# Decoder layer: LoRA attention, cross-context mixing, top-2 mixture-of-experts feed-forward

A Trainium2 kernel in raw Bass, and a series of changes to it. Each change is traced through the code, then its result is given.

The first half is a software pipeline over the NB batches: `pipeline` calls each engine's `body` with the next batch being projected, the current one in attention, the previous one in mixing and normalisation, and the one before that in routing. The tensor engine writes scores, projections and transposes into PSUM banks such as `S`, `PV` and `M`; the scalar and vector engines empty them, the GpSimd engine clears rows, helps with the GELU and scatters routed rows, and the sync engine issues most of the loads and stores. The second half walks TILES tiles of 256 routed rows through one expert each and scatters the results, and a final loop combines the two expert outputs per token and normalises them. Ordering between engines is by explicit semaphores: each producer increments a count on completion and each consumer waits for the value that belongs to its batch, group or tile. The helper `wait` emits nothing when its threshold is a Python integer of 0 or less.

## The inputs

The reference program's inputs, by name, type and shape:

~~~text
x: float32 [16, 256, 256]
ctx_1024: float32 [16, 120, 256]
L0_attn_Wq: float32 [256, 256]
L0_attn_bq: float32 [256]
L0_attn_Aq: float32 [8, 256]
L0_attn_Bq: float32 [256, 8]
L0_attn_Wk: float32 [256, 256]
L0_attn_bk: float32 [256]
L0_attn_Ak: float32 [8, 256]
L0_attn_Bk: float32 [256, 8]
L0_attn_Wv: float32 [256, 256]
L0_attn_bv: float32 [256]
L0_attn_Av: float32 [8, 256]
L0_attn_Bv: float32 [256, 8]
L0_attn_Wo: float32 [256, 256]
L0_attn_bo: float32 [256]
L0_attn_Ao: float32 [8, 256]
L0_attn_Bo: float32 [256, 8]
L0_ffn_Wg: float32 [256, 8]
L0_ffn_W1: float32 [8, 256, 1024]
L0_ffn_W2: float32 [8, 1024, 256]
~~~

## The kernel

This version passes the check below. Parts that the changes do not touch are left out, as marked.

~~~python
import concourse.bass as bass
from concourse import mybir
from contextlib import ExitStack
class Chain:
    def __init__(self, eng, sem, piece, steps):
        self.eng, self.sem, self.base, self.steps, self.n = eng, sem, piece * steps, steps, 0
    def __call__(self, ins, wait=None):
        self.n += 1
        assert self.n <= self.steps
        ins.then_inc(self.sem, 1)
        if wait:
            wait(self.eng, (self.sem, self.base + self.n))
        else:
            self.eng.wait_ge(self.sem, self.base + self.n)
    def end(self):
        assert self.n == self.steps, (self.n, self.steps)
class Stages:
    def __init__(self, i, batches):
        self.next = 0 <= i + 1 < batches
        self.cur = 0 <= i < batches
        self.post = 0 <= i - 1 < batches
        self.gate = 0 <= i - 2 < batches
def decoder_layer(nc, x, xT, ctx, ctxT, WqT, WkT, WvT, WoT, Aq, Ak, Av, Ao, BqT, BkT, BvT, BoT,
# ... lines 24 to 26 left out
    ALU, ACT, AX = mybir.AluOpType, mybir.ActivationFunctionType, mybir.AxisListType
    ds = bass.ds
    P = 128
    NB, T, C = x.shape
    S2 = ctx.shape[1]
    R = Aq.shape[0]
    LORA = 2.0
    D = 16
    H = C // D
    KC, TC = C // P, T // P
    HG = 4
    G = H // HG
    HR = P // HG
    MROW = 4 * D
    KROWS = MROW + 2
    E, F = W1.shape[0], W1.shape[2]
    FC = F // P
    N = NB * T
    NT = N // P
    ET = 256
    ETC = ET // P
    CAP = N + ET
    TILES = (2 * N + E * (ET - 1)) // ET
    ROW = C + 2
    DROP = 2 * N
    EPS = 1e-5
    XS, WS = 4.0, 16.0
    EXP_MASK, EXP_ONE = 0x7F800000, 1 << 23
    CUM = 288
    ROOT_BITS = 0x5F3759DF
    GELU_A, GELU_C = 0.044715, 0.7978845608028654
# ... lines 58 to 62 left out
    q_parts = nc.dram_tensor("q_parts", [H, 3, D, T], F32, kind="Internal").ap()
    k_parts = nc.dram_tensor("k_parts", [H, 2, D, T], F32, kind="Internal").ap()
    x2_rows = nc.dram_tensor("x2_rows", [N, C], F32, kind="Internal").ap()
    sent = nc.dram_tensor("sent", [E * CAP, ROW], F32, kind="Internal").ap()
    mixed = nc.dram_tensor("mixed", [2 * N, C], F32, kind="Internal").ap()
# ... lines 68 to 70 left out
    with es:
        def sem(name):
            return es.enter_context(nc.semaphore(name))
        def pb(name):
            return es.enter_context(nc.psum_tensor(name, [P, 512], F32))
# ... lines 76 to 181 left out
        S = [pb(f"S{i}") for i in range(2)]
        ST = [pb(f"ST{i}") for i in range(2)]
        PV = [pb(f"PV{i}") for i in range(2)]
        M = [pb(f"M{i}") for i in range(2)]
        HB = [S[0], S[1], ST[0], ST[1]]
        YB, XB = PV, M[0]
# ... lines 188 to 271 left out
        FOLDS = 4
        CHOICE_STEPS, SEAT_STEPS, TABLE_STEPS = 6, 5, 14
        NEWTON = 3
        NORM_STEPS = 2 + 2 + 3 * NEWTON + 1
        FIN_STEPS = 2 + NORM_STEPS
        block = es.enter_context(nc.Block())
        def wait(eng, s, value):
            if not isinstance(value, int) or value > 0:
                eng.wait_ge(s, value)
        def pipeline(eng, body):
            for i in range(-1, 3):
                body(i, Stages(i, NB))
            with eng.Fori(0, NB - 4, 1) as n:
                body(n + 3, Stages(3, NB))
            for i in range(NB - 1, NB + 2):
                body(i, Stages(i, NB))
        def wait_apart(eng, *waits):
            values = [(s, v if isinstance(v, int) else eng.to_reg(v)) for s, v in waits]
            eng.wait_ge(const_ready, 1)
            for s, value in values:
                wait(eng, s, value)
        def at(v, n):
            return v[n] if isinstance(n, int) else v[ds(n, 1)][0]
        def min_of(n):
            return min(n, NB) if isinstance(n, int) else n
        def scored(i, g, st):
            return (i, g + 1, st.cur) if g < G - 1 else (i + 1, 0, st.next)
        @block.sync
        def _(sp):
# ... lines 301 to 325 left out
            def body(i, st):
                b = i + 1
                if st.next:
                    wait(sp, v_proj, b)
                    sp.dma_start(xT_sb[:, :, :], at(x_ch, b)).then_inc(xT_loaded, 16)
                if st.post:
                    wait(sp, xo_done, i - 1)
                    sp.dma_start(cT[:, :, :], at(ctx_ch, i - 1)).then_inc(cT_loaded, 16)
                    sp.dma_start(cr[:, :], at(ctx, i - 1)).then_inc(cr_loaded, 16)
                for g in range(G):
                    if st.next and g < KC:
                        wait_apart(sp, (qk_low, KC * b + g + 1), *((slot_loaded[gg], 64 * b) for gg in (2 * g, 2 * g + 1)))
                        heads = slice(g * P // D, (g + 1) * P // D)
                        for scratch, s, src in ((q_parts, 0, 0), (q_parts, 1, 1), (q_parts, 2, 0),
                                                (k_parts, 0, 2), (k_parts, 1, 3)):
                            sp.dma_start(scratch[heads, s], part[:, src, :].bitcast(F32)).then_inc(part_sent[g], 16)
                    if g == 0 and (st.gate or st.post):
                        wait(sp, x2_ready, min_of(i - 1))
                    if g == 0 and st.post:
                        sp.dma_start(x1[:, :, :], at(x_tok, i - 1)).then_inc(x_loaded, 16)
                    if g == 0 and st.gate:
                        x2_v = x2_rows.rearrange("(b c p) n -> b p c n", p=P, c=TC)
                        sp.dma_start(at(x2_v, i - 2), x2[:, :, 0:C]).then_inc(x2_stored, 16)
                    if st.next:
                        wait_apart(sp, (part_sent[g // 2], 80 * (b + 1)), (st_done, H * i + HG * (g + 1)))
                        hd = slice(g * HG, (g + 1) * HG)
                        for dst, row, src in ((qs, 0, q_rows[0:2 * D, hd]), (qs, 2 * D, q_rows[D:3 * D, hd]),
                                              (ks, 0, k_rows[:, hd]), (ks, 2 * D, k_rows[:, hd])):
                            sp.dma_start(dst[row:row + 2 * D, g, :, :].bitcast(F32), src).then_inc(slot_loaded[g], 16)
            pipeline(sp, body)
            def load_tile(t):
                row = sp.value_load(tab[0:1, 1, t:t + 1] if isinstance(t, int) else tab[0:1, 1, ds(t, 1)],
                                    min_val=0, max_val=E * CAP - ET)
                sp.dma_start(xt[:, :, :], sent[ds(row, ET), :].rearrange("(c p) n -> p c n", p=P)).then_inc(tile_loaded, 16)
            sp.wait_ge(table, TABLE_STEPS)
            sp.wait_ge(pad_sent, 16 * E)
            sp.wait_ge(rows_sent, 64 * NB)
            load_tile(0)
            with sp.Fori(0, TILES - 1, 1) as t:
                sp.wait_ge(turned, t + 1)
                sp.wait_ge(dest_chain, 3 * t + 1)
                load_tile(t + 1)
            sp.wait_ge(y_sent, 16 * ETC * TILES)
            sp.wait_ge(x2_stored, 16 * NB)
            fin_x = x2_rows.rearrange("(b c p) n -> b p c n", p=P, c=TC)
            fin_y = [mixed[k * N:(k + 1) * N, :].rearrange("(b c p) n -> b p c n", p=P, c=TC) for k in range(2)]
            out_v = out.rearrange("b (c p) n -> b p c n", p=P)
            def load_fin(n, q):
                b = n * 2 + q
                sp.dma_start(fx[q][:, :, :], at(fin_x, b)).then_inc(fin_loaded[q], 16)
                for k in range(2):
                    sp.dma_start(fy[q][:, k, :, :], at(fin_y[k], b)).then_inc(fin_loaded[q], 16)
            def store_fin(n, q):
                b = n * 2 + q
                sp.wait_ge(fin_ready, TC * (b + 1))
                sp.dma_start(at(out_v, b), fo[q][:, :, :]).then_inc(fin_stored[q], 16)
            load_fin(0, 0)
            load_fin(0, 1)
            with sp.Fori(0, NB // 2 - 1, 1) as n:
                for q in range(2):
                    store_fin(n, q)
                    load_fin(n + 1, q)
            for q in range(2):
                store_fin(NB // 2 - 1, q)
            for q in range(2):
                sp.wait_ge(fin_stored[q], 16 * NB // 2)
        @block.gpsimd
        def _(pool):
            g = nc.gpsimd
            g.memset(wo[:, :, :], 0.0)
            g.memset(ident[:, :], 0.0)
            g.memset(before[:, :], 1.0)
            g.memset(ones_sq[:, :], 1.0)
            g.memset(ones_2[:, :], 1.0)
            g.iota(iota_e[:, :], pattern=[[1, E]], base=0, channel_multiplier=0, allow_small_or_imprecise_dtypes=True)
            g.iota(count[:, :], pattern=[[CAP, E]], base=0, channel_multiplier=0, allow_small_or_imprecise_dtypes=True)
            g.iota(token[:, :], pattern=[[P, TC]], base=0, channel_multiplier=1, allow_small_or_imprecise_dtypes=True)
            g.memset(lora_ao[:, :, :], 0.0).then_inc(const_ready, 1)
            pool.wait_ge(const_ready, 1)
            g.affine_select(out=ident[:, :], in_=ident[:, :], compare_op=ALU.not_equal, fill=1.0,
                            base=0, pattern=[[-1, P]], channel_multiplier=1)
            g.affine_select(out=before[:, :], in_=before[:, :], compare_op=ALU.is_gt, fill=0.0,
                            base=0, pattern=[[1, P]], channel_multiplier=-1).then_inc(const_ready, 1)
            pool.wait_ge(low_done, 2 * E)
            pool.wait_ge(scale_done, E + 1)
            pool.wait_ge(fold_done, FOLDS)
            g.memset(ks[MROW:KROWS, :, :, :].bitcast(F32), 1.0).then_inc(rows_const, 1)
            pool.wait_ge(rows_const, 1)
            g.memset(va[:, :, :, D:HR], 1.0).then_inc(rows_const, 1)
            pool.wait_ge(rows_const, 2)
            def body(i, st):
                for gr in range(G):
                    if st.next:
                        wait_apart(pool, (st_done, H * i + HG * (gr + 1)))
                        g.memset(qs[MROW:KROWS, gr, :, :].bitcast(F32), 0.0).then_inc(mrow_zero, 1)
                        zeroed = [(mrow_zero, G * (i + 1) + gr + 1)]
                    else:
                        zeroed = []
                    if gr == 2 and st.post:
                        wait_apart(pool, (h_copied, i), *zeroed)
                        link = Chain(pool, gelu_in, i - 1, 3)
                        link(g.tensor_tensor(hu, hv, hv, ALU.mult), wait_apart)
                        link(g.tensor_scalar(hu, hu, GELU_A, 1.0, ALU.mult, ALU.add), wait_apart)
                        link(g.tensor_tensor(hu, hu, hv, ALU.mult), wait_apart)
                    if gr == 3 and st.post:
                        wait_apart(pool, (tanh_done, i), *zeroed)
                        link = Chain(pool, gelu_out, i - 1, 2)
                        link(g.tensor_scalar(hu, hu, 1.0, None, ALU.add), wait_apart)
                        link(g.tensor_tensor(hv, hu, hv, ALU.mult), wait_apart)
                    if gr == 3 and st.gate:
                        wait_apart(pool, (x2_ready, i - 1), (choice, CHOICE_STEPS * (i - 1)), (seat_chain, SEAT_STEPS * (i - 1)))
                        for k in range(2):
                            for c in range(TC):
                                g.indirect_dma_start(
                                    out=sent, out_offset=bass.IndirectOffsetOnAxis(seat_i[:, k, c:c + 1], 0),
                                    in_=x2[:, c, :], in_offset=None).then_inc(rows_sent, 16)
            pipeline(pool, body)
            pool.wait_ge(rows_sent, 64 * NB)
            g.memset(pad[:, :, :], 0.0).then_inc(post_const, 1)
            pool.wait_ge(post_const, 1)
            g.memset(pad[:, :, C:C + 1], float(DROP))
            g.memset(ones_e[:, :], 1.0)
            g.iota(fulls[:, :], pattern=[[ET, N // ET]], base=0, channel_multiplier=0, allow_small_or_imprecise_dtypes=True)
            g.iota(tau[:, :], pattern=[[1, TILES]], base=0, channel_multiplier=0,
                   allow_small_or_imprecise_dtypes=True).then_inc(post_const, 1)
            pool.wait_ge(table, TABLE_STEPS)
            pool.wait_ge(post_const, 2)
            for e in range(E):
                row = pool.value_load(cnt_i[0:1, e:e + 1], min_val=0, max_val=E * CAP - ET)
                pool.dma_start(sent[ds(row, ET), :].rearrange("(c p) n -> p c n", p=P), pad[:, :, :]).then_inc(pad_sent, 16)
            with pool.Fori(0, TILES, 1) as t:
                wait_apart(pool, (y_copied, t + 1), (dest_chain, 3 * t + 3))
                for c in range(ETC):
                    g.indirect_dma_start(
# ... lines 460 to 462 left out
        def _(act):
# ... lines 464 to 469 left out
            def body(i, st):
                b = i + 1
                for g in range(G):
                    sb_, sg, s_on = scored(i, g, st)
                    for j in range(HG):
                        if st.cur:
                            act.wait_ge(st_done, H * i + HG * g + j + 1)
                            wait(act, pv_done, G * i + g)
                            a.activation(pt[:, j, :], ST[j % 2][:, :], ACT.Exp).then_inc(exp_done, 1)
                        if j == 1 and g == 0 and st.gate:
                            act.wait_ge(ln2_stats, NORM_STEPS * (i - 1))
                            wait(act, x2_stored, 16 * (i - 2))
                            wait(act, rows_sent, 64 * (i - 2))
                            for c in range(TC):
                                last = a.activation(x2[:, c, 0:C], x1[:, c, :], ACT.Identity, bias=rstd[:, 1, c, 1:2],
                                                    scale=rstd[:, 1, c, 0:1])
                            last.then_inc(x2_ready, 1)
                        if j == 1 and g == 3 and st.post:
                            act.wait_ge(gelu_in, 3 * i)
                            a.activation(hu, hu, ACT.Tanh, scale=GELU_C).then_inc(tanh_done, 1)
                    if g < KC and st.next:
                        act.wait_ge(qk_proj, KC * b + g + 1)
                        wait(act, part_sent[1 - g], 80 * (b + g))
                        for n in range(2):
                            last = a.activation(part[:, 2 * n, :], M[0][:, n * T:(n + 1) * T], ACT.Identity,
                                                bias=bqk[:, n, g:g + 1])
                        last.then_inc(qk_high, 1)
                    if g == 2 and st.post:
                        act.wait_ge(ln1_stats, NORM_STEPS * i)
                        for c in range(TC):
                            last = a.activation(x1[:, c, :], x1[:, c, :], ACT.Identity, bias=rstd[:, 0, c, 1:2],
                                                scale=rstd[:, 0, c, 0:1])
                        last.then_inc(x1_ready, 1)
                        act.wait_ge(x1T_done, i)
                        a.activation(x1T[:, :, :].rearrange("p k t -> p (k t)"), M[0][:, :], ACT.Copy).then_inc(x1T_copied, 1)
                    if s_on:
                        act.wait_ge(mT_done, G * sb_ + sg + 1)
                        wait(act, mrow_set[sg - 1], 16 * (sb_ + 1) if sg else 16 * sb_)
                        a.activation(mT[:, :], M[1][0:2 * HG, 0:T], ACT.Copy).then_inc(mT_copied, 1)
                        act.wait_ge(mT_copied, G * sb_ + sg + 1)
                        act.dma_start(qs[MROW:KROWS, sg, :, :].bitcast(F32), mT[:, :]).then_inc(mrow_set[sg], 16)
                    if g == 1 and st.gate:
                        act.wait_ge(lg_done, i - 1)
                        wait(act, choice, CHOICE_STEPS * (i - 2))
                        a.activation(lg[:, :, :].rearrange("p c e -> p (c e)"), M[1][:, T:T + TC * E], ACT.Copy).then_inc(lg_copied, 1)
                    if g == 0 and st.gate:
                        act.wait_ge(x2T_done, i - 1)
                        a.activation(x2T[:, :, :].rearrange("p k t -> p (k t)"), M[1][:, :], ACT.Copy).then_inc(x2T_copied, 1)
                    if g == 2 and (st.post or st.gate):
                        act.wait_ge(mid_done, i)
                    if g == 2 and st.gate:
                        wait(act, seat_chain, SEAT_STEPS * (i - 2))
                        a.activation(cum[:, :, :].rearrange("p c e -> p (c e)"), M[1][:, CUM:CUM + 3 * E], ACT.Copy).then_inc(cum_copied, 1)
                    if g == 2 and st.post:
                        a.activation(hv, M[1][0:S2, 0:T], ACT.Copy).then_inc(h_copied, 1)
# ... lines 525 to 527 left out
            def turn(t):
                act.wait_ge(turned, t + 1)
                a.activation(xs[0][:, :, :].rearrange("p k t -> p (k t)"), XB[:, :], ACT.Copy, scale=XS).then_inc(xs_high_done, 1)
            def tile(t, more):
                for q in range(FC // 2):
                    act.wait_ge(up_done, FC // 2 * t + q + 1)
                    a.activation(hs[0][:, 2 * q:2 * q + 2, :].rearrange("p f t -> p (f t)"), HB[q][:, :], ACT.Relu).then_inc(hid_high, 1)
                if more:
                    turn(t + 1)
                act.wait_ge(down_done, t + 1)
                wait(act, y_sent, 16 * ETC * t)
                for c in range(ETC):
                    last = a.activation(ys[:, c, :], YB[c][:, 0:C], ACT.Copy)
                last.then_inc(y_copied, 1)
            turn(0)
            with act.Fori(0, TILES - 1, 1) as t:
                tile(t, True)
            tile(TILES - 1, False)
            def fin(n, q):
                act.wait_ge(fin_chain, FIN_STEPS * (2 * n + q + 1))
                wait(act, fin_stored[q], 16 * n)
                for c in range(TC):
                    a.activation(fo[q][:, c, :], fx[q][:, c, :], ACT.Identity, bias=frs[:, q, c, 1:2],
                                 scale=frs[:, q, c, 0:1]).then_inc(fin_ready, 1)
            with act.Fori(0, NB // 2, 1) as n:
                for q in range(2):
                    fin(n, q)
        @block.vector
        def _(dve):
            v = nc.vector
            dve.wait_ge(lora_loaded, 16 * 14)
            dve.wait_ge(wo_loaded, 16 * 6)
            for n, w_sb in enumerate((wq, wk, wv)):
                dve.wait_ge(lora_done, n + 1)
                flat = w_sb[:, :, :].rearrange("p k n -> p (k n)")
                last = v.scalar_tensor_tensor(flat, (S[0], S[1], ST[0])[n][:, :], LORA, flat, ALU.mult, ALU.add)
                if n:
                    last.then_inc(fold_done, 1)
                else:
                    link = Chain(dve, fold_chain, 0, 1)
                    link(last)
                    v.tensor_scalar(flat, flat, float(D) ** -0.5, None, ALU.mult)
# ... lines 570 to 575 left out
            for e in range(E):
                dve.wait_ge(stage_loaded[e % 2], 32 * (e // 2 + 1))
                v.tensor_reduce(absmax[:, :], stage[e % 2][:, :, :], AX.X, ALU.max, apply_absolute_value=True).then_inc(absmax_done, 1)
                link = Chain(dve, diag_chain, e, 1)
                dve.wait_ge(absmax_turned, e + 1)
                link(v.tensor_reduce(peak[:, :], M[0][0:2, 0:P], AX.X, ALU.max))
                v.tensor_scalar(diag[:, :], ident[0:2, 0:2], peak[:, 0:1], None, ALU.mult).then_inc(diag_done, 1)
                dve.wait_ge(peak_spread, e + 1)
                link = Chain(dve, scale_chain, e, 2)
# ... lines 585 to 605 left out
            def norm_stats(eng_sem, piece, z, which):
                link = Chain(dve, eng_sem, piece, NORM_STEPS)
                for c in range(TC):
                    last = v.bn_stats(bn[:, which, c, :], z[:, c, :])
                link(last, wait_apart)
                for c in range(TC):
                    last = v.bn_aggr(mv[:, which, c, :], bn[:, which, c, :])
                link(last)
                scale_and_shift(link, mv[:, which], rstd[:, which], root[:, which])
                link.end()
            def body(i, st):
                b = i + 1
                for g in range(G):
                    sb_, sg, s_on = scored(i, g, st)
                    if s_on:
                        for j in range(HG):
                            dve.wait_ge(s_done, H * sb_ + HG * sg + j + 1)
                            v.tensor_reduce(mx[:, :, j], S[j % 2][:, :].rearrange("p (c t) -> p c t", c=TC), AX.X,
                                            ALU.max, negate=True).then_inc(max_done, 1)
                        dve.wait_ge(max_done, H * sb_ + HG * (sg + 1))
                        wait(dve, mT_done, G * sb_ + sg)
                        link = Chain(dve, msplit, G * sb_ + sg, 2)
                        link(v.tensor_copy(mm[:, :, 0:HG], mx[:, :, :]))
                        v.tensor_tensor(mm[:, :, HG:2 * HG], mx[:, :, :], mm[:, :, 0:HG].bitcast(F32), ALU.subtract).then_inc(msplit, 1)
                    if g < KC and st.next:
                        dve.wait_ge(qk_high, KC * b + g + 1)
# ... lines 632 to 636 left out
                        dve.wait_ge(v_proj, b + 1)
                        wait(dve, pv_done, G * b)
                        for c in range(TC):
                            last = v.tensor_tensor(va[:, c, :, 0:D], M[0][:, c * C:(c + 1) * C].rearrange("p (h d) -> p h d", d=D),
                                                   bv_all[:, :].rearrange("p (h d) -> p h d", d=D), ALU.add)
                        last.then_inc(v_ready, 1)
                    if g % 2 and st.cur:
                        wait_apart(dve, (pv_done, G * i + g + 1), (o_done, i))
                        pair = on[:, g - 1:g + 1, :].rearrange("p g t -> p (g t)")
                        v.stream_shuffle(pair, PV[g // 2][:, :], [r + D if r < D else r for r in range(HR)]).then_inc(den_ready, 1)
                        dve.wait_ge(den_ready, 4 * i + g)
                        v.reciprocal(pair, pair).then_inc(den_ready, 1)
                        dve.wait_ge(den_ready, 4 * i + g + 1)
                        v.tensor_tensor(pair, PV[g // 2][:, :], pair, ALU.mult).then_inc(norm_done, 1)
                    if g == 1 and st.gate:
                        dve.wait_ge(lg_copied, i - 1)
                        c0 = ds((i - 2) * TC, TC) if not isinstance(i, int) else slice((i - 2) * TC, (i - 1) * TC)
                        wait(dve, rows_sent, 64 * (i - 2))
                        link = Chain(dve, choice, i - 2, CHOICE_STEPS)
                        v.tensor_copy(logits[:, c0, :], lg[:, :, :])
                        for c in range(TC):
                            last = v.max(lg8[:, c, :], lg[:, c, :])
                        link(last, wait_apart)
                        for c in range(TC):
                            last = v.max_index(ix8[:, c, :], lg8[:, c, :], lg[:, c, :])
                        link(last)
                        for k in range(2):
                            last = v.tensor_tensor(pick[:, k, :, :], iota_e[:, :].unsqueeze(1).to_broadcast([P, TC, E]),
                                                   ix8[:, :, k:k + 1].to_broadcast([P, TC, E]), ALU.is_equal)
                        link(last)
                        v.tensor_copy(picked[:, :, c0], ix8[:, :, 0:2].rearrange("p c k -> p k c"))
                        v.tensor_copy(x2[:, :, C], token[:, :])
                        link(v.tensor_tensor(mask[:, :, :], pick[:, 0], pick[:, 1], ALU.add))
                        link(v.tensor_copy(x2[:, :, C + 1], ix8[:, :, 0]))
                        link(v.tensor_scalar(token[:, :], token[:, :], float(T), None, ALU.add))
                    if g == 1 and st.post:
                        dve.wait_ge(o_done, i)
                        dve.wait_ge(x_loaded, 16 * i)
                        flat = x1[:, :, :].rearrange("p c n -> p (c n)")
                        v.tensor_tensor(flat, M[1][:, :], flat, ALU.add).then_inc(z1_done, 1)
                        dve.wait_ge(z1_done, i)
                        norm_stats(ln1_stats, i - 1, x1, 0)
                    if g == 2 and st.gate:
                        dve.wait_ge(cum_copied, i - 1)
                        link = Chain(dve, seat_chain, i - 2, SEAT_STEPS)
                        link(v.tensor_tensor(seat[:, :, :], cum[:, 0:TC, :], count[:, :].unsqueeze(1).to_broadcast([P, TC, E]), ALU.add))
                        link(v.tensor_tensor(count[:, :], cum[:, TC, :], count[:, :], ALU.add))
                        for k in range(2):
                            last = v.tensor_tensor(pick[:, k], pick[:, k], seat[:, :, :], ALU.mult)
                        link(last)
                        link(v.tensor_reduce(seat_k[:, :, :], pick[:, :, :, :], AX.X, ALU.add))
                        wait(dve, rows_sent, 64 * (i - 2))
                        link(v.tensor_copy(seat_i[:, :, :], seat_k[:, :, :]))
                    if g == 3 and st.post:
                        dve.wait_ge(xo_done, i)
                        flat = x1[:, :, :].rearrange("p c n -> p (c n)")
                        v.scalar_tensor_tensor(flat, M[1][:, :], 0.5, flat, ALU.mult, ALU.add).then_inc(z2_done, 1)
                        dve.wait_ge(z2_done, i)
                        norm_stats(ln2_stats, i - 1, x1, 1)
# ... lines 696 to 707 left out
            link(v.tensor_scalar(tau[:, :], tau[:, :], num[:, 0:1], None, ALU.min))
            link(v.tensor_tensor(by_e[:, :, :], last_of[:, :].unsqueeze(1).to_broadcast([P, TILES, E]),
                                 tau[:, :].unsqueeze(2).to_broadcast([P, TILES, E]), ALU.is_le))
            link(v.tensor_reduce(tile_e[:, :], by_e[:, :, :], AX.X, ALU.add))
            v.tensor_copy(tab[:, 0, :], tile_e[:, :])
# ... lines 713 to 721 left out
            def spread(t):
                return t.unsqueeze(2).to_broadcast([P, NT, E])
            def gating_weights():
                n = [1]
                def link(ins):
                    n[0] += 1
                    ins.then_inc(gating, 1)
                    dve.wait_ge(gating, n[0])
# ... lines 730 to 750 left out
            def turn(t):
                dve.wait_ge(xs_high_done, t + 1)
                v.scalar_tensor_tensor(xs[1][:, :, :].rearrange("p k t -> p (k t)"), XB[:, :], XS,
                                       xs[0][:, :, :].rearrange("p k t -> p (k t)"), ALU.mult, ALU.subtract).then_inc(xs_low_done, 1)
            def dests(t):
                dve.wait_ge(tile_loaded, 16 * (t + 1))
                link = Chain(dve, dest_chain, t, 3)
                link(v.tensor_copy(meta_next[:, :, :], xt[:, :, C:ROW]))
                e_col = tile_e[:, t:t + 1] if isinstance(t, int) else tile_e[:, ds(t, 1)]
                link(v.tensor_scalar(other[:, :], meta_next[:, :, 1], e_col, float(N), ALU.not_equal, ALU.mult))
                wait(dve, y_sent, 16 * ETC * t)
                link(v.tensor_tensor(dest[:, :], other[:, :], meta_next[:, :, 0], ALU.add))
            def tile(t, more):
                for q in range(FC // 2):
                    dve.wait_ge(hid_high, FC // 2 * t + q + 1)
                    v.scalar_tensor_tensor(hs[1][:, 2 * q:2 * q + 2, :].rearrange("p f t -> p (f t)"), HB[q][:, :], 0.0,
                                           hs[0][:, 2 * q:2 * q + 2, :].rearrange("p f t -> p (f t)"),
                                           ALU.max, ALU.subtract).then_inc(hid_low, 1)
                dests(t)
                if more:
                    turn(t + 1)
            turn(0)
            with dve.Fori(0, TILES - 1, 1) as t:
                tile(t, True)
            tile(TILES - 1, False)
            def fin(n, q):
                dve.wait_ge(fin_loaded[q], 48 * (n + 1))
                link = Chain(dve, fin_chain, 2 * n + q, FIN_STEPS)
                for k in range(2):
                    for c in range(TC):
                        t = 2 * (2 * n + q) + c
                        w_col = weight[:, k, ds(t, 1)]
                        last = v.scalar_tensor_tensor(fx[q][:, c, :], fy[q][:, k, c, :], w_col, fx[q][:, c, :], ALU.mult, ALU.add)
                    link(last)
                for c in range(TC):
                    last = v.bn_stats(fbn[:, q, c, :], fx[q][:, c, :])
                link(last, wait_apart)
                for c in range(TC):
                    last = v.bn_aggr(fmv[:, q, c, :], fbn[:, q, c, :])
                link(last)
                scale_and_shift(link, fmv[:, q], frs[:, q], froot[:, q])
                link.end()
            with dve.Fori(0, NB // 2, 1) as n:
                for q in range(2):
                    fin(n, q)
        @block.tensor
        def _(pe):
            mmul = nc.tensor.matmul
            pe.wait_ge(lora_loaded, 16 * 14)
            pe.wait_ge(wo_loaded, 16 * 6)
            for n in range(3):
                for k in range(KC):
                    last = mmul((S[0], S[1], ST[0])[n][:, k * C:(k + 1) * C], lora_a[:, n, k * P:(k + 1) * P], lora_b[:, n, :],
                                start=True, stop=True)
                last.then_inc(lora_done, 1)
            for g in range(G):
# ... lines 807 to 810 left out
            for e in range(E):
                pe.wait_ge(absmax_done, e + 1)
                nc.tensor.transpose(M[0][0:2, 0:P], absmax[:, :], ident[:, :]).then_inc(absmax_turned, 1)
                pe.wait_ge(diag_done, e + 1)
                mmul(M[1][:, 0:2], ones_2[:, :], diag[:, :], start=True, stop=True).then_inc(peak_spread, 1)
            def mixing_bank_free(i, g):
                if g == 0:
                    wait(pe, z2_done, min_of(i - 1))
                elif g == 1:
                    wait(pe, x2T_copied, min_of(i - 1))
                elif g == 2:
                    wait(pe, z1_done, min_of(i))
                else:
                    wait(pe, h_copied, min_of(i))
                    wait(pe, cum_copied, min_of(i - 1))
            def body(i, st):
                b = i + 1
                for g in range(G):
# ... lines 829 to 851 left out
                    if g == 2 and st.post:
# ... lines 853 to 857 left out
                        for k in range(KC):
                            for c in range(TC):
                                last = nc.tensor.transpose(M[0][:, k * T + c * P:k * T + (c + 1) * P], x1[:, c, k * P:(k + 1) * P], ident[:, :])
                        last.then_inc(x1T_done, 1)
                    if g == 3 and st.next:
                        if st.post:
                            pe.wait_ge(x1T_copied, i)
                        else:
                            pe.wait_ge(qk_low, KC * (b + 1))
                        for c in range(TC):
                            for k in range(KC):
                                last = mmul(M[0][:, c * C:(c + 1) * C], xT_sb[:, k, c * P:(c + 1) * P], wv[:, k, :],
                                            start=k == 0, stop=k == KC - 1)
                        last.then_inc(v_proj, 1)
                    if g == 3 and s_on and not st.cur:
                        for j in range(HG):
                            score(sb_, sg, j)
                    mixing_bank_free(i, g)
                    if g == 1 and st.gate:
                        pe.wait_ge(x2T_copied, i - 1)
                        for c in range(TC):
                            for k in range(KC):
                                last = mmul(M[1][:, T + c * E:T + (c + 1) * E], x2T[:, k, c * P:(c + 1) * P], wg[:, k, :],
                                            start=k == 0, stop=k == KC - 1)
                        last.then_inc(lg_done, 1)
                    if s_on:
                        pe.wait_ge(msplit, 2 * (G * sb_ + sg + 1))
                        wait(pe, mT_copied, G * sb_ + sg)
                        for c in range(TC):
                            last = nc.tensor.transpose(M[1][0:2 * HG, c * P:(c + 1) * P], mm[:, c, :].bitcast(F32), ident[:, :])
                        last.then_inc(mT_done, 1)
                    if st.cur:
                        pe.wait_ge(exp_done, H * i + HG * (g + 1))
                        pe.wait_ge(v_ready, i + 1)
# ... lines 892 to 897 left out
                        last.then_inc(pv_done, 1)
                    if s_on:
                        pe.wait_ge(mT_copied, G * sb_ + sg + 1)
                    if g == 0 and st.gate:
                        pe.wait_ge(x2_ready, i - 1)
                        for k in range(KC):
                            for c in range(TC):
                                last = nc.tensor.transpose(M[1][:, k * T + c * P:k * T + (c + 1) * P], x2[:, c, k * P:(k + 1) * P], ident[:, :])
                        last.then_inc(x2T_done, 1)
                    if g == 1 and st.post:
                        pe.wait_ge(norm_done, 2 * i)
                        wait(pe, lg_copied, min_of(i - 1))
                        for c in range(TC):
                            for gg in range(G):
# ... lines 912 to 914 left out
                    if g == 2 and (st.post or st.gate):
# ... lines 916 to 923 left out
                        if st.post:
                            pe.wait_ge(x1T_copied, i)
                            pe.wait_ge(cT_loaded, 16 * i)
                            for k in range(KC):
                                last = mmul(M[1][0:S2, 0:T], cT[:, k, :], x1T[:, k, :], start=k == 0, stop=k == KC - 1)
                        last.then_inc(mid_done, 1)
                    if g == 3 and st.post:
                        pe.wait_ge(gelu_out, 2 * i)
# ... lines 932 to 934 left out
                        last.then_inc(xo_done, 1)
            def score(sb_, sg, j):
                if j == 0:
                    pe.wait_ge(slot_loaded[sg], 64 * (sb_ + 1))
                    pe.wait_ge(mrow_zero, G * sb_ + sg + 1)
                wait(pe, max_done, H * sb_ + HG * sg + j - 1)
                for c in range(TC):
                    last = mmul(S[j % 2][:, c * T:(c + 1) * T], qs[0:KROWS, sg, j, c * P:(c + 1) * P],
                                ks[0:KROWS, sg, j, :], start=True, stop=True)
                last.then_inc(s_done, 1)
            pe.wait_ge(rows_const, 2)
            pe.wait_ge(fold_done, FOLDS)
            pe.wait_ge(scale_done, E + 1)
# ... lines 948 to 950 left out
            def turn(t):
                pe.wait_ge(tile_loaded, 16 * (t + 1))
                wait(pe, xs_low_done, t)
                for k in range(KC):
                    for c in range(ETC):
                        last = nc.tensor.transpose(XB[:, k * ET + c * P:k * ET + (c + 1) * P], xt[:, c, k * P:(k + 1) * P], ident[:, :])
                last.then_inc(turned, 1)
            def tile(t, more):
                e = pe.value_load(tab[0:1, 0, t:t + 1] if isinstance(t, int) else tab[0:1, 0, ds(t, 1)], min_val=0, max_val=E - 1)
                pe.wait_ge(xs_low_done, t + 1)
                for q in range(FC // 2):
                    for f in (2 * q, 2 * q + 1):
                        n = 0
                        for k in range(KC):
                            for w, xp in ((w_high[0], xs[0]), (w_high[0], xs[1]), (w_low[0], xs[0])):
                                last = mmul(HB[q][:, f % 2 * ET:(f % 2 + 1) * ET],
                                            w[:, ds(e, 1), k * F + f * P:k * F + (f + 1) * P].rearrange("p a f -> p (a f)"),
                                            xp[:, k, :], start=n == 0, stop=n == 3 * KC - 1)
                                n += 1
                    last.then_inc(up_done, 1)
                if more:
                    turn(t + 1)
                wait(pe, y_copied, t)
                for f in range(FC):
                    if f % 2 == 0:
                        pe.wait_ge(hid_low, FC // 2 * t + f // 2 + 1)
                    for c in range(ETC):
                        for n, (w, hp) in enumerate(((w_high[1], hs[0]), (w_high[1], hs[1]), (w_low[1], hs[0]))):
                            last = mmul(YB[c][:, 0:C], hp[:, f, c * P:(c + 1) * P],
                                        w[:, ds(e, 1), f * C:(f + 1) * C].rearrange("p a f -> p (a f)"),
                                        start=f == 0 and n == 0, stop=f == FC - 1 and n == 2)
                last.then_inc(down_done, 1)
            turn(0)
            with pe.Fori(0, TILES - 1, 1) as t:
                tile(t, True)
            tile(TILES - 1, False)
def kernel(x, ctx_1024, L0_attn_Wq, L0_attn_bq, L0_attn_Aq, L0_attn_Bq, L0_attn_Wk, L0_attn_bk, L0_attn_Ak,
           L0_attn_Bk, L0_attn_Wv, L0_attn_bv, L0_attn_Av, L0_attn_Bv, L0_attn_Wo, L0_attn_bo, L0_attn_Ao,
           L0_attn_Bo, L0_ffn_Wg, L0_ffn_W1, L0_ffn_W2):
    import numpy as np
    import concourse.bacc as bacc
    from concourse.bass_utils import run_bass_kernel_spmd
    def turned(a):
        return np.ascontiguousarray(np.swapaxes(np.asarray(a), -1, -2))
    def columns(a):
        return turned(np.asarray(a).reshape(-1, 128))
    arrays = {
        "x": np.asarray(x), "xT": turned(x), "ctx": np.asarray(ctx_1024), "ctxT": turned(ctx_1024),
        "WqT": turned(L0_attn_Wq), "WkT": turned(L0_attn_Wk), "WvT": turned(L0_attn_Wv), "WoT": turned(L0_attn_Wo),
        "Aq": np.asarray(L0_attn_Aq), "Ak": np.asarray(L0_attn_Ak), "Av": np.asarray(L0_attn_Av), "Ao": np.asarray(L0_attn_Ao),
        "BqT": turned(L0_attn_Bq), "BkT": turned(L0_attn_Bk), "BvT": turned(L0_attn_Bv), "BoT": turned(L0_attn_Bo),
        "bq": columns(L0_attn_bq), "bk": columns(L0_attn_bk), "bv": np.asarray(L0_attn_bv), "bo": np.asarray(L0_attn_bo),
        "Wg": np.asarray(L0_ffn_Wg), "W1": np.asarray(L0_ffn_W1), "W2": np.asarray(L0_ffn_W2),
    }
    arrays = {"in_" + k: np.ascontiguousarray(a) for k, a in arrays.items()}
    nc = bacc.Bacc("TRN2", target_bir_lowering=False, num_devices=1)
    args = [nc.dram_tensor(k, a.shape, mybir.dt.from_np(a.dtype), kind="ExternalInput").ap() for k, a in arrays.items()]
    out = nc.dram_tensor("out", x.shape, mybir.dt.float32, kind="ExternalOutput").ap()
    decoder_layer(nc, *args, out)
    result = run_bass_kernel_spmd(nc, [arrays], core_ids=[0])
    return result.results[0]["out"]
~~~

## The check

Each version is built for the chip and then run in the instruction-level simulator with its race detector on. The run must end, and the outputs must be finite and agree with the reference within bounds. A version can fail by a data race (a PSUM bank conflict among them), a semaphore race, a deadlock, NaN or inf, wrong values, a read of memory that it has not written, or a refusal by the build. The simulator fills memory that was never written with NaN and refuses most reads of bytes that still belong to an earlier tile.

## Change 1, to the kernel above

~~~diff
--- before.py
+++ after.py
@@ -549,9 +549,11 @@
                 for c in range(TC):
                     a.activation(fo[q][:, c, :], fx[q][:, c, :], ACT.Identity, bias=frs[:, q, c, 1:2],
                                  scale=frs[:, q, c, 0:1]).then_inc(fin_ready, 1)
-            with act.Fori(0, NB // 2, 1) as n:
+            for q in range(2):
+                fin(0, q)
+            with act.Fori(0, NB // 2 - 1, 1) as n:
                 for q in range(2):
-                    fin(n, q)
+                    fin(n + 1, q)
         @block.vector
         def _(dve):
             v = nc.vector
@@ -770,8 +772,9 @@
                 if more:
                     turn(t + 1)
             turn(0)
-            with dve.Fori(0, TILES - 1, 1) as t:
-                tile(t, True)
+            tile(0, True)
+            with dve.Fori(0, TILES - 2, 1) as t:
+                tile(t + 1, True)
             tile(TILES - 1, False)
             def fin(n, q):
                 dve.wait_ge(fin_loaded[q], 48 * (n + 1))
@@ -981,8 +984,9 @@
                                         start=f == 0 and n == 0, stop=f == FC - 1 and n == 2)
                 last.then_inc(down_done, 1)
             turn(0)
-            with pe.Fori(0, TILES - 1, 1) as t:
-                tile(t, True)
+            tile(0, True)
+            with pe.Fori(0, TILES - 2, 1) as t:
+                tile(t + 1, True)
             tile(TILES - 1, False)
 def kernel(x, ctx_1024, L0_attn_Wq, L0_attn_bq, L0_attn_Aq, L0_attn_Bq, L0_attn_Wk, L0_attn_bk, L0_attn_Ak,
            L0_attn_Bk, L0_attn_Wv, L0_attn_bv, L0_attn_Av, L0_attn_Bv, L0_attn_Wo, L0_attn_bo, L0_attn_Ao,
~~~

The first iteration is peeled out of the scalar engine's `fin` loop and the vector and tensor engines' `tile` loops, and each loop runs one iteration fewer with its index shifted by one. Two things are to be checked: whether the peeled and shifted calls cover every index exactly once and in order, and whether waits skipped at literal index 0 guard nothing that index needs.

`fin(0, q)` runs for q = 0 and 1, and the loop then calls `fin(n + 1, q)` for n + 1 = 1 to NB // 2 - 1, so each pair occurs once in ascending order. On the vector and tensor engines `tile(0, True)`, indices 1 to TILES - 2 from the loop, and `tile(TILES - 1, False)` make TILES calls. `turn(0)` stands ahead and each `tile(t, True)` calls `turn(t + 1)`, which gives turns 0 to TILES - 1 once each.

At index 0 the dropped waits are `wait(act, fin_stored[q], 16 * n)`, `wait(dve, y_sent, 16 * ETC * t)` and `wait(pe, y_copied, t)`. Each has threshold 0, which any count satisfies. The first store of `fo[q]` waits for `fin_ready`, and the first tile scatter waits for `(dest_chain, 3 * t + 3)`, so neither buffer has an earlier reader in its loop.

`YB` is `PV`. The tensor engine has passed `pe.wait_ge(norm_done, 2 * i)` with i = NB, and `norm_done` gains two per batch, so every vector read of `PV` has finished before tile 0 writes there.

Verdict: it passes the check.

Result: the version passed the check.

## Change 2, on top of change 1

~~~diff
--- before.py
+++ after.py
@@ -540,8 +540,9 @@
                     last = a.activation(ys[:, c, :], YB[c][:, 0:C], ACT.Copy)
                 last.then_inc(y_copied, 1)
             turn(0)
-            with act.Fori(0, TILES - 1, 1) as t:
-                tile(t, True)
+            tile(0, True)
+            with act.Fori(0, TILES - 2, 1) as t:
+                tile(t + 1, True)
             tile(TILES - 1, False)
             def fin(n, q):
                 act.wait_ge(fin_chain, FIN_STEPS * (2 * n + q + 1))
@@ -549,11 +550,9 @@
                 for c in range(TC):
                     a.activation(fo[q][:, c, :], fx[q][:, c, :], ACT.Identity, bias=frs[:, q, c, 1:2],
                                  scale=frs[:, q, c, 0:1]).then_inc(fin_ready, 1)
-            for q in range(2):
-                fin(0, q)
-            with act.Fori(0, NB // 2 - 1, 1) as n:
+            with act.Fori(0, NB // 2, 1) as n:
                 for q in range(2):
-                    fin(n + 1, q)
+                    fin(n, q)
         @block.vector
         def _(dve):
             v = nc.vector
~~~

The first iteration is peeled out of the scalar engine's `tile` loop, and its `fin` loop returns to a single loop over all `NB // 2` indices. Two things are to be checked: whether `tile(0, True)` may write `ys` without a `y_sent` wait, and whether the new call sequence brings `hid_high`, `xs_high_done`, `y_copied` and `fin_ready` to the counts the other engines await.

In `tile(0, True)` the line `wait(act, y_sent, 16 * ETC * t)` has threshold 0 and is dropped. The Pool engine's scatter of a tile stands behind `(y_copied, t + 1)`, and the first increment of `y_copied` follows both `ys` writes of `tile(0, True)`, so no scatter can be reading `ys` earlier. The loop's first call, `tile(1, True)`, waits for 16 * 2 * 1 = 32, the two scatters of tile 0.

The tile indices are 0, then 1 to TILES - 2, then TILES - 1: TILES calls. Each adds FC // 2 to `hid_high` and 1 to `y_copied`, so the totals FC // 2 * TILES and TILES equal the last thresholds on the vector and Pool engines. `turn(0)` and the TILES - 1 calls with `more` bring `xs_high_done` to TILES, the vector engine's last `turn` threshold.

The `fin` loop makes NB // 2 * 2 calls of TC increments, so `fin_ready` reaches TC * NB, which `store_fin` awaits at b = NB - 1. With n = 0 in a register, its `fin_stored[q]` wait asks for 0 and passes.

Verdict: it passes the check.

Result: the version passed the check.

## Change 3, to the kernel above

~~~diff
--- before.py
+++ after.py
@@ -677,7 +677,8 @@
                         dve.wait_ge(z1_done, i)
                         norm_stats(ln1_stats, i - 1, x1, 0)
                     if g == 2 and st.gate:
-                        dve.wait_ge(cum_copied, i - 1)
+                        dve.wait_ge(mid_done, i)
+                        cum = M[1][:, 288:288 + 3 * E].rearrange("p (c e) -> p c e", e=E)
                         link = Chain(dve, seat_chain, i - 2, SEAT_STEPS)
                         link(v.tensor_tensor(seat[:, :, :], cum[:, 0:TC, :], count[:, :].unsqueeze(1).to_broadcast([P, TC, E]), ALU.add))
                         link(v.tensor_tensor(count[:, :], cum[:, TC, :], count[:, :], ALU.add))
~~~

The vector engine's seat computation now waits on `mid_done` and reads the cumulative counts directly from `M[1]` instead of from the scalar engine's copy in `cum`. Two things are to be checked: whether the vector engine's reads of `M[1]` finish before the tensor engine next overwrites those columns, at every pipeline stage, and whether no other engine accesses that bank while they run.

The reads of `M[1]` are the first two links of `seat_chain`, and each link waits for its own completion before the vector engine goes on. At i = 2, the first pass with `st.gate`, the tensor engine's g == 3 transposes into `M[1]` stand behind `pe.wait_ge(msplit, 2 * (G * sb_ + sg + 1))`. The vector engine makes that count at the top of its g == 3, after the seat chain. The first place holds there.

The scalar engine's copy of the same counts remains. At g == 2 it passes `act.wait_ge(mid_done, i)`, then `wait(act, seat_chain, SEAT_STEPS * (i - 2))`, which is 0 at i = 2 and dropped. It then reads `M[1][:, CUM:CUM + 3 * E]`, with `CUM = 288`. The vector engine passes `dve.wait_ge(mid_done, i)` and reads columns from 288 on. Both are released by `mid_done` at 2, on all 128 partitions of one bank, and neither waits for the other.

The Trainium skill's page "PSUM — Partial Sum Buffer" says two engines on one bank and quadrant collide, two reads included. The reads are unordered and collide.

Verdict: it fails with a data race.

Result: the version failed with a data race.

~~~text
PsumBankConflict: PSUM bank conflict (core 0): Activation READ(M1) and the earlier DVE READ(M1) both use PSUM bank 7, partitions 0-31, and nothing orders them: the earlier instruction is DVE instruction #245 and engine Activation is only synchronized with DVE instructions through #244. Two engines may not access one 2048-byte PSUM bank within the same 32-partition quadrant at the same time, reads included and whether or not their bytes overlap (here partitions 0-127 on DVE and 0-127 on Activation): the bank is one single-ported RAM per partition and the hardware does not arbitrate. On trn2 the NEFF runs to completion and NRT reports TRAINIUM_NC_ERROR_TYPE_PSUM_COLLISION (NRT_EXEC_COMPLETED_WITH_ERR, code 1004), a colliding read can return corrupted data and a colliding Activation or DVE write is mostly dropped; measured for every pairing of a PE write, an Activation read or write and a DVE read or write in one block, clean across quadrants and across banks. Order the two with a semaphore wait, or put them on different banks. (neuron-cc's scheduler fences such pairs, in a pass concourse does not run; Tile serializes the accesses to each PSUM bank.)
[cut]
~~~
